# A change to a kernel

A Trainium2 kernel in raw Bass. Each change is traced through the code before it is run; then its result is given, and at the end why.

## The inputs

From the reference program:

~~~python
kernel_name = 'mk_gps_d1_gnn_r8_8fad8c'
~~~

The reference program's inputs, by name, type and shape:

~~~text
x: float32 [6250, 256]
src: int32 [200000]
dst: int32 [200000]
L0_gnn_W0: float32 [256, 256]
L0_gnn_att_src0: float32 [4, 64]
L0_gnn_att_dst0: float32 [4, 64]
L0_gnn_bias0: float32 [256]
L0_gnn_ln_g0: float32 [256]
L0_gnn_ln_b0: float32 [256]
L0_gnn_W1: float32 [256, 256]
L0_gnn_att_src1: float32 [4, 64]
L0_gnn_att_dst1: float32 [4, 64]
L0_gnn_bias1: float32 [256]
L0_gnn_ln_g1: float32 [256]
L0_gnn_ln_b1: float32 [256]
L0_gnn_W2: float32 [256, 256]
L0_gnn_att_src2: float32 [1, 256]
L0_gnn_att_dst2: float32 [1, 256]
L0_gnn_bias2: float32 [256]
L0_gnn_ln_g2: float32 [256]
L0_gnn_ln_b2: float32 [256]
L0_mix_Wqkv: float32 [768, 256]
L0_mix_ln1_g: float32 [256]
L0_mix_ln1_b: float32 [256]
L0_mix_W1: float32 [256, 256]
L0_mix_b1: float32 [256]
L0_mix_W2: float32 [256, 256]
L0_mix_b2: float32 [256]
L0_mix_ln2_g: float32 [256]
L0_mix_ln2_b: float32 [256]
L0_ffn_gamma: float32 [256]
L0_ffn_beta: float32 [256]
L0_ffn_Wr: float32 [256, 8]
L0_ffn_br: float32 [8]
L0_ffn_W1: float32 [8, 256, 512]
L0_ffn_b1: float32 [8, 512]
L0_ffn_W2: float32 [8, 512, 256]
L0_ffn_b2: float32 [8, 256]
~~~

## The kernel

This version passes the check below. Parts that the changes do not touch are left out, as marked.

~~~python
from contextlib import ExitStack
import concourse.bass as bass
from concourse import mybir
F32 = mybir.dt.float32
BF16 = mybir.dt.bfloat16
I32 = mybir.dt.int32
ALU = mybir.AluOpType
ACT = mybir.ActivationFunctionType
AX = mybir.AxisListType
P = 128
N = 6250
C = 256
# ... lines 13 to 16 left out
H = 4
D = C // H
RW = C + H
GE = 2 * P
TG = -(-E // GE)
WG = 8
WS = 2 * WG
NW = 4 * (-(-(TG + NB - 1) // (4 * WG)))
# ... lines 25 to 27 left out
BIG = float(2.0 ** 120)
SLOPE = 0.2
LN_EPS = 1e-5
RING = 4
ROWS_SEEN = "a node block is at most NB - 1, as the walk clamps it"
class Chain:
    def __init__(self, eng, sem, base=0):
        self.eng, self.sem, self.base, self.n = eng, sem, base, 0
    def add(self, ins):
        ins.then_inc(self.sem, 1)
        self.n += 1
    def wait(self):
        self.eng.wait_ge(self.sem, self.base + self.n)
    def link(self, ins):
        self.add(ins)
        self.wait()
def wait_apart(eng, sem, value, passed):
    eng.wait_ge(sem, value)
    eng.sem_inc(passed, 1)
class Phase:
# ... lines 48 to 57 left out
    def sb(self, name, shape, dt=F32):
        return self.ctx.enter_context(self.nc.sbuf_tensor(f"{self.name}_{name}", shape, dt))
    def ps(self, name, shape, dt=F32):
        return self.ctx.enter_context(self.nc.psum_tensor(f"{self.name}_{name}", shape, dt))
    def sem(self, name):
        self.sems.append(self.nc.alloc_semaphore(f"{self.name}_{name}"))
        return self.sems[-1]
    def block(self):
        return self.ctx.enter_context(self.nc.Block())
def prepare_walk(nc, src, dst, st, dr):
    pad_rows = TG + 1
    with Phase(nc, "walk") as ph:
# ... lines 70 to 79 left out
        grp = ph.sb("grp", [P, GC])
        grpI = ph.sb("grpI", [P, GC], I32)
        blk = ph.sb("blk", [P, GC])
        row_blk = ph.sb("row_blk", [P, GC * P])
# ... lines 84 to 89 stand in the diff
        Sf = ph.sb("Sf", [P, GC, 2, P])
        rel = ph.sb("rel", [P, GC, 2, P])
        last = ph.sb("last", [P, GC, 2, P])
        rst = ph.sb("rst", [P, GC, 2, P], BF16)
        ps_row = ph.ps("ps_row", [P, 2, 512])
        ps_col = ph.ps("ps_col", [P, 512])
        ps_tr = ph.ps("ps_tr", [P, 4, 512])
# ... lines 97 to 116 left out
        flat = dr["dst_pad"].rearrange("t e -> (t e)")
        flat_s = dr["src_pad"].rearrange("t e -> (t e)")
        @block.sync
        def _(sp):
# ... lines 121 to 124 left out
            for n, to in enumerate((flat, flat_s)):
                sp.dma_start(to[E:pad_rows * GE].rearrange("(a b) -> a b", a=1), pad[:, n, :]).then_inc(pads_in, 16)
# ... lines 127 to 139 left out
        def _(g):
# ... lines 141 to 149 left out
            g.memset(st["ident"][:, :], 0.0).then_inc(pool, 1)
# ... lines 151 to 159 left out
            for c in range(GC):
                g.indirect_dma_start(Dg[:, c, :, :].rearrange("p a b -> p (a b)"), None, dr["dst_pad"],
                                     bass.IndirectOffsetOnAxis(grpI[:, c:c + 1], 0)).then_inc(dst_rows, 16)
                g.indirect_dma_start(Sg[:, c, :, :].rearrange("p a b -> p (a b)"), None, dr["src_pad"],
                                     bass.IndirectOffsetOnAxis(grpI[:, c:c + 1], 0)).then_inc(src_rows, 16)
        @block.vector
        def _(v):
# ... lines 167 to 184 left out
            ch.link(v.tensor_tensor(blk[:, :], iota_gp[:, :], grp[:, :], ALU.subtract))
            ch.link(v.tensor_scalar(blk[:, :], blk[:, :], float(NB - 1), float(P), ALU.min, ALU.mult))
            for c in range(2):
                ch.add(v.tensor_tensor(row_blk[:, c * rowT:(c + 1) * rowT], iota_g[:, c * rowT:(c + 1) * rowT],
                                       ps_row[:, c, 0:rowT], ALU.subtract))
            ch.wait()
            ch.link(v.tensor_scalar(row_blk[:, 0:NG], row_blk[:, 0:NG], float(NB - 1), None, ALU.min))
# ... lines 192 to 197 stand in the diff
            ch.link(v.tensor_copy(st["words"][:, :], wordS[:, :]))
            v.wait_ge(dst_rows, 16 * GC)
            v.wait_ge(src_rows, 16 * GC)
            ch.add(v.tensor_copy(Df[:, :, :, :], Dg[:, :, :, :]))
# ... lines 202 to 204 left out
            ch.wait()
            for c in range(GC):
                v.tensor_scalar(rel[:, c, :, :], Df[:, c, :, :], blk[:, c:c + 1], None, ALU.subtract).then_inc(rows_ready, 1)
            v.tensor_tensor(last[:, :, :, 0:P - 1], Df[:, :, :, 0:P - 1], Df[:, :, :, 1:P], ALU.not_equal).then_inc(rows_ready, 1)
            v.wait_ge(rows_ready, 2 + GC)
            v.tensor_scalar(rst[:, :, :, 1:P], last[:, :, :, 0:P - 1], -BIG, None, ALU.mult).then_inc(reset_ready, 1)
            for c in range(GC):
                n = min(P, NG - c * P)
                v.wait_ge(turned, c + 1)
                for m, t in enumerate(("srcT", "relT", "lastT")):
# ... lines 215 to 259 left out
def node_phase(nc, layer, st, io, dr):
    first, final = layer == 0, layer == 3
    acc, ADM, own = st["acc"], st["ADM"], st["own"]
    with Phase(nc, f"node{layer}") as ph:
# ... lines 264 to 281 left out
        tu = ph.sb("tu", [P, 2, NB * H])
        lr = ph.sb("lr", [P, 2, NB * H])
# ... lines 284 to 289 left out
        consts = ph.sem("consts")
# ... lines 291 to 320 left out
        def by_head(ap):
            return ap.rearrange("p (h f) -> p h f", h=H)
# ... lines 323 to 361 left out
        def _(g):
            g.memset(att[:, :, :], 0.0).then_inc(att_clear, 1)
            g.memset(eps[:, :], LN_EPS).then_inc(consts, 1)
            if first:
                g.memset(acc[:, :, :], 0.0).then_inc(consts, 1)
            def step(i, half, last):
                b = 2 * i + half
                g.wait_ge(h_ready, b + 2)
                to = "x2" if final else "h"
                g.dma_start(padded_rows(dr[to], i, half), Hn[:, half, :]).then_inc(h_out[half], 16)
# ... lines 372 to 375 left out
            if not first and not final:
                g.memset(acc[:, :, :], 0.0).then_inc(consts, 1)
# ... lines 378 to 383 left out
        def _(v):
            v.sem_inc(h_ready, 1)
            c0 = Chain(v, pre)
            if not final:
# ... lines 388 to 390 left out
                for k in range(2):
                    for n in range(2):
                        sc = psS[:, k * 2 * H + n * H:k * 2 * H + (n + 1) * H]
                        if n:
                            v.tensor_copy(Wx[:, k, RW:RW + H], sc).then_inc(wx_ready, 1)
                        else:
                            v.tensor_copy(by_head(Wx[:, k, 0:RW])[:, :, D], sc).then_inc(wx_ready, 1)
                    v.tensor_copy(head_view(Wx[:, k, 0:RW]), by_head(W[:, k, :])).then_inc(wx_ready, 1)
            if not first:
# ... lines 400 to 407 left out
                sums = acc[:, :, :].rearrange("p b (h f) -> p b h f", h=H)[:, :, :, D]
# ... lines 409 to 434 left out
            def finish(i, half, last):
# ... lines 436 to 445 left out
                if first:
                    v.tensor_scalar(hn, o, mv[:, half, 0:1], rstd[:, half, :], ALU.subtract, ALU.mult).then_inc(h_ready, 1)
# ... lines 448 to 469 left out
        def _(a):
            a.wait_ge(consts, 1 + first)
            if not final:
                for s in (hT_ready, ext_ready):
                    a.sem_inc(s, 2)
            if not first:
                a.wait_ge(pre, 4)
                a.activation(es[:, :, :], tu[:, 0, :].rearrange("p (b h) -> p b h", h=H), ACT.Exp).then_inc(es_ready, 1)
# ... lines 478 to 481 left out
            def step(i, half, last):
# ... lines 483 to 489 left out
                a.activation(hT[:, half, :, :].rearrange("p a b -> p (a b)"), psA[half][:, 0:C], ACT.Copy).then_inc(hT_ready, 1)
# ... lines 491 to 497 left out
                a.activation(ext[:, half, :], psB[half][:, 0:RW], ACT.Copy).then_inc(ext_ready, 1)
            over_tiles(a, step)
        @block.tensor
        def _(pe):
            if final:
                return
            pe.sem_inc(turned, 2)
            pe.sem_inc(projected, 2)
# ... lines 506 to 517 left out
            def step(i, half, last):
# ... lines 519 to 521 left out
                for k in range(2):
                    mm = pe.transpose(psA[half][:, k * P:(k + 1) * P], Hn[:, half, k * P:(k + 1) * P], st["ident"][:, :])
                mm.then_inc(turned, 1)
                pe.wait_ge(hT_ready, b + 3)
                pe.wait_ge(ext_ready, b + 1)
                for k in range(2):
                    mm = pe.matmul(psB[half][:, 0:RW + H], hT[:, half, k, :], Wx[:, k, :], start=(k == 0), stop=(k == 1))
                mm.then_inc(projected, 1)
# ... lines 530 to 562 stand in the diff
        score_ready = ph.sem("score_ready")
        score_turned = ph.sem("score_turned")
        ran = ph.sem("ran")
        run_turned = ph.sem("run_turned")
        lastv_ready = ph.sem("lastv_ready")
# ... lines 568 to 575 stand in the diff
        fd_ready = ph.sem("fd_ready")
        fade_ready = ph.sem("fade_ready")
# ... lines 578 to 590 stand in the diff
        def ghj(ap):
# ... lines 592 to 603 stand in the diff
            for g in range(WG):
                b = nc.s_assert_within(b, 0, NB - 1, skip_runtime_bounds_check_because=ROWS_SEEN)
                yield b
                if g < WG - 1:
                    b = eng.snap(b + ((word >> (6 + g)) & 1))
        @block.sync
        def _(sp):
            def step(i, r, last):
                w = 4 * i + r
                sp.wait_ge(ran, w + 1)
                sp.dma_start(reset[:, r, :], dr["reset"].rearrange("g h j e -> (g h j) e")[bass.ds(w * S3, S3), :]
# ... lines 615 to 617 left out
        def _(g):
            def step(i, r, last):
                w = 4 * i + r
                g.wait_ge(index_ready, w + 1)
                wait_apart(g, summed, WG * (w + 1), passed_pool)
                for s in range(WS):
                    g.indirect_dma_start(G[r][:, s, :], None, dr["rows"],
                                         bass.IndirectOffsetOnAxis(index[r][:, s:s + 1], 0)).then_inc(gathered[r], 16)
            over_windows(g, step)
# ... lines 627 to 651 stand in the diff
                a.wait_ge(faded, w)
# ... lines 653 to 682 stand in the diff
                pe.wait_ge(ran, w + 1 + RING)
                wait_apart(pe, lastv_ready, w, passed)
                pe.transpose(ps_s[:, 256:256 + S3], run[:, :], ident[0:S3, 0:S3]).then_inc(run_turned, 1)
# ... lines 686 to 804 stand in the diff
                v.tensor_tensor(g4[:, :, 0:D], g4[:, :, 0:D], g4[:, :, D:D + 1].broadcast_to([P, 4 * H, D]), ALU.mult
# ... lines 806 to 880 stand in the diff
        mv = ph.sb("mv", [P, NB, 2])
        sd = ph.sb("sd", [P, NB])
        rstd = ph.sb("rstd", [P, NB])
        eps = ph.sb("eps", [P, 1])
# ... lines 885 to 894 left out
        def tile(t, b):
            return t[:, bass.ds(b, 1), :].rearrange("p a c -> p (a c)")
        @block.sync
        def _(sp):
            if gain is not None:
                for n, vec in enumerate((gain, offset)):
# ... lines 901 to 910 left out
        def _(v):
# ... lines 912 to 919 left out
            if gain is None:
                with v.Fori(0, NB) as b:
                    v.tensor_scalar(tile(buf, b), tile(buf, b), tile(mv, b)[:, 0:1], rstd[:, bass.ds(b, 1)],
                                    ALU.subtract, ALU.mult).then_inc(scaled, 1)
            else:
                v.wait_ge(vecs_in, 32)
                with v.Fori(0, NB) as b:
                    v.scalar_tensor_tensor(out=tile(buf, b), in0=tile(buf, b), scalar=tile(mv, b)[:, 0:1],
                                           in1=vecs[:, 0, :], op0=ALU.subtract, op1=ALU.mult).then_inc(centred, 1)
                v.wait_ge(centred, NB)
                with v.Fori(0, NB) as b:
                    v.scalar_tensor_tensor(out=tile(buf, b), in0=tile(buf, b), scalar=rstd[:, bass.ds(b, 1)],
                                           in1=vecs[:, 1, :], op0=ALU.mult, op1=ALU.add).then_inc(scaled, 1)
            v.wait_ge(scaled, NB)
def move_tiles(nc, name, to, of):
    with Phase(nc, name) as ph:
# ... lines 936 to 941 left out
        def _(v):
            if len(of.shape) == 2 and of.shape[0] == N:
                v.memset(to[:, NB - 1, :], 0.0).then_inc(cleared, 1)
        @block.sync
        def _(sp):
            if len(of.shape) == 2 and of.shape[0] == N:
                full = (NB - 1) * P
                sp.dma_start(to[:, 0:NB - 1, :], of[0:full, :].rearrange("(b p) c -> p b c", p=P)).then_inc(moved, 16)
                sp.wait_ge(cleared, 1)
                sp.dma_start(to[0:TAIL, NB - 1, :], of[full:N, :]).then_inc(moved, 16)
                sp.wait_ge(moved, 32)
            else:
                sp.dma_start(rows(to, 0, NB), rows(of, 0, NB)).then_inc(moved, 16)
# ... lines 955 to 957 left out
GH = P // M_D
def turn_weights(nc, name, w_dram, out, ident):
    rows = w_dram.shape[0]
    with Phase(nc, name) as ph:
        w = ph.sb("w", [P, rows // P, C])
        ps = [ph.ps(f"ps{k}", [P, 512]) for k in range(2)]
# ... lines 964 to 996 left out
        mm = pe.transpose(ps[:, k * P:(k + 1) * P], stage[:, half, k * P:(k + 1) * P], ident[:, :])
    return mm
def mix_keys(nc, st, XN, WT, KV):
    ident = st["ident"]
    VW = P + 2
    with Phase(nc, "keys") as ph:
# ... lines 1003 to 1030 left out
        def _(pe):
            for s in (turned, kv_ready, outer):
                pe.sem_inc(s, 2)
            pe.wait_ge(ones_set, 1)
            def keys_values(b, half):
                pe.wait_ge(staged, b + 1)
                pe.wait_ge(xT_ready, b + 1)
                turn_tile(pe, stage, half, psA[half], ident).then_inc(turned, 1)
# ... lines 1039 to 1065 left out
        def _(a):
            a.sem_inc(xT_ready, 2)
            a.sem_inc(v_ready, 2)
            a.wait_ge(ones_set, 1)
            def step(i, half, last):
# ... lines 1071 to 1073 left out
                a.activation(xs[:, half, :], psA[half][:, 0:C], ACT.Copy).then_inc(xT_ready, 1)
# ... lines 1075 to 1104 left out
def mix_queries(nc, st, XN, WT, KV):
    ident = st["ident"]
    with Phase(nc, "queries") as ph:
# ... lines 1108 to 1125 left out
        chain = ph.sem("chain")
# ... lines 1127 to 1174 left out
        def _(v):
# ... lines 1176 to 1185 left out
            def result(b, half):
# ... lines 1187 to 1193 left out
                for g in range(2):
                    ins = v.tensor_tensor(t[:, half, g * P:(g + 1) * P].rearrange("p (h m) -> p h m", h=GH),
# ... lines 1196 to 1210 left out
def mix_mlp(nc, st, io, XN, W1T, W2T):
    ident = st["ident"]
    with Phase(nc, "mlp") as ph:
# ... lines 1214 to 1230 left out
        added = ph.sem("added")
# ... lines 1232 to 1241 left out
        def _(pe):
            for s in (turned, hidden, y_ready):
                pe.sem_inc(s, 2)
            def up(b, half):
# ... lines 1246 to 1255 left out
            def down(b, half):
# ... lines 1257 to 1270 left out
        def _(a):
# ... lines 1272 to 1279 left out
            def step(i, half, last):
# ... lines 1281 to 1285 left out
                for g in range(2):
                    ins = a.activation(hs[:, half, g * P:(g + 1) * P], psH[half][:, g * P:(g + 1) * P], ACT.Gelu,
# ... lines 1288 to 1309 left out
def route(nc, st, io, XN, xT, wts):
    ident, iota = st["ident"], st["iota"]
    with Phase(nc, "route") as ph:
# ... lines 1313 to 1317 left out
        top = ph.sb("top", [P, NB, 8])
# ... lines 1319 to 1335 left out
        chain = ph.sem("chain")
# ... lines 1337 to 1378 left out
        def _(v):
            v.sem_inc(biased, 2)
# ... lines 1381 to 1387 left out
            for b in range(NB):
                v.max(top[:, b, :], lg[:, b, :]).then_inc(topped, 1)
            v.wait_ge(topped, NB)
            for b in range(NB):
                v.max_index(topi[:, b, :], top[:, b, :], lg[:, b, :]).then_inc(found, 1)
            v.tensor_tensor(gap[:, :], top[:, :, 1], top[:, :, 0], ALU.subtract).then_inc(gap_ready, 1)
# ... lines 1394 to 1404 left out
            ch.wait()
            for k in range(2):
                ch.add(v.tensor_tensor(pick[:, k, :, :], pick[:, k, :, :], w[:, :, k:k + 1].broadcast_to([P, NB, EX]), ALU.mult))
            ch.wait()
            ch.link(v.tensor_tensor(wts[:, :, :], pick[:, 0, :, :], pick[:, 1, :, :], ALU.add))
def experts(nc, st, io, xT, wts, dr, out):
    ident = st["ident"]
    with Phase(nc, "experts") as ph:
# ... lines 1413 to 1438 left out
        R = EX + 1
# ... lines 1440 to 1460 left out
        def _(g):
            g.sem_inc(stored, 2)
            def step(i, half, nt):
                q = 2 * i + half
                g.wait_ge(w_turned, q + 1)
                g.tensor_copy(wst[:, 0:nt, :], wts[:, bass.ds(q * GT, nt), :]).then_inc(staged, 1)
# ... lines 1467 to 1473 left out
                g.sem_inc(stored, 1)
            over_groups(g, step)
        @block.tensor
        def _(pe):
            pe.sem_inc(w_turned, 1)
            pe.sem_inc(y_ready, 1)
            pe.wait_ge(w1_in, 16 * (EX + 1))
            pe.wait_ge(w2_in, 16 * (EX + 1))
            def step(i, half, nt):
# ... lines 1483 to 1485 left out
                def up(e):
# ... lines 1487 to 1494 left out
                def down(e):
# ... lines 1496 to 1518 left out
        def _(a):
            a.sem_inc(gelu_ready, HC)
            a.wait_ge(w1_in, 16 * (EX + 1))
            def step(i, half, nt):
# ... lines 1523 to 1527 left out
                a.activation(wT[:, 0:nt * P], psH[0][0:EX, 0:nt * P], ACT.Copy).then_inc(wT_ready, 1)
# ... lines 1529 to 1537 left out
        def _(v):
            v.sem_inc(y_read, 1)
            def step(i, half, nt):
# ... lines 1541 to 1544 left out
                for e in range(-1, EX):
                    for t in range(nt):
                        v.wait_ge(y_ready, y0 + (e + 1) * nt + t + 1)
                        y = Y[:, half, t, :]
                        if e < 0:
                            ins = v.tensor_tensor(y, psY[t][:, 0:C], X2[:, half, t, :], ALU.add)
                        else:
                            v.wait_ge(y_read, y0 + e * nt + t + 1)
                            ins = v.scalar_tensor_tensor(out=y, in0=psY[t][:, 0:C],
                                                         scalar=wts[:, bass.ds(q * GT + t, 1), e:e + 1].rearrange("p a b -> p (a b)"),
                                                         in1=y, op0=ALU.mult, op1=ALU.add)
                        ins.then_inc(y_read, 1)
            over_groups(v, step)
def build(nc, io, out):
    def dram(name, shape, dt=F32):
        return nc.dram_tensor(name, shape, dt, kind="Internal").ap()
    dr = {"src_pad": dram("src_pad", (TG + 1, GE), I32), "dst_pad": dram("dst_pad", (TG + 1, GE), I32),
          "reset": dram("reset", (NG, H, 2, P), BF16), "rows": dram("rows", (NPAD, RW)),
          "h": dram("h", (NPAD, C)), "mix": dram("mix", (NPAD, C)), "x2": dram("x2", (NPAD, C))}
    with ExitStack() as ctx:
        def sb(name, shape, dt=F32):
            return ctx.enter_context(nc.sbuf_tensor(name, shape, dt))
        st = {"ident": sb("ident", [P, P]), "iota": sb("iota", [P, P])}
        with ExitStack() as inner:
            def sbi(name, shape, dt=F32):
                return inner.enter_context(nc.sbuf_tensor(name, shape, dt))
# ... lines 1571 to 1576 stand in the diff
                WT = mx.enter_context(nc.sbuf_tensor("WT", [P, 2, 3 * C], F32))
                W1T = mx.enter_context(nc.sbuf_tensor("W1T", [P, 2, C], F32))
                W2T = mx.enter_context(nc.sbuf_tensor("W2T", [P, 2, C], F32))
                KV = mx.enter_context(nc.sbuf_tensor("KV", [P, 2, P + GH], F32))
                turn_weights(nc, "turn_qkv", io["mix_Wqkv"], WT, st["ident"])
                turn_weights(nc, "turn_w1", io["mix_W1"], W1T, st["ident"])
                turn_weights(nc, "turn_w2", io["mix_W2"], W2T, st["ident"])
# ... lines 1584 to 1591 left out
            st["acc"] = sbi("acc", [P, NB, RW])
            st["ADM"] = sbi("ADM", [P, NB, 2 * H])
            st["own"] = sbi("own", [P, NB, H])
# ... lines 1595 to 1625 left out
~~~

## The check

Each version is built for the chip and then run in the instruction-level simulator with its race detector on. The run must end, and the outputs must be finite and agree with the reference within bounds. A version can fail by a data race, a semaphore race, a deadlock, NaN or inf, wrong values, a read of memory that it has not written, or a refusal by the build. The simulator fills memory that was never written with NaN and refuses most reads of bytes that still belong to an earlier tile.

## Change 1, to the kernel above

~~~diff
--- before.py
+++ after.py
@@ -84,6 +84,7 @@
         wordF = ph.sb("wordF", [P, NW, WG])
         wordS = ph.sb("wordS", [P, NW])
         pow2 = ph.sb("pow2", [P, WG])
+        rise = ph.sb("rise", [P, NW, WG])
         Dg = ph.sb("Dg", [P, GC, 2, P], I32)
         Sg = ph.sb("Sg", [P, GC, 2, P], I32)
         Df = ph.sb("Df", [P, GC, 2, P])
@@ -192,6 +193,15 @@
             rb = row_blk[:, 0:NG].rearrange("p (w g) -> p w g", g=WG)
             ch.add(v.tensor_copy(wordF[:, :, 0:1], rb[:, :, 0:1]))
             ch.link(v.tensor_tensor(wordF[:, :, 1:WG], rb[:, :, 1:WG], rb[:, :, 0:WG - 1], ALU.subtract))
+            ch.link(v.tensor_scalar(rise[:, :, 1:WG], wordF[:, :, 1:WG], -BIG, None, ALU.mult))
+            for h in range(H):
+                up = st["rises"][:, :, 0, h * WG:(h + 1) * WG]
+                down = st["rises"][:, :, 1, h * WG:(h + 1) * WG]
+                ch.add(v.tensor_copy(up[:, :, 1:WG], rise[:, :, 1:WG]))
+                for n in range(1, WG):
+                    ch.add(v.tensor_copy(down[:, :, n:n + 1], rise[:, :, WG - n:WG - n + 1]))
+                for to in (up, down):
+                    ch.add(v.memset(to[:, :, 0:1], -BIG))
             ch.link(v.tensor_tensor(wordF[:, :, 1:WG], wordF[:, :, 1:WG],
                                     pow2[:, 1:WG].unsqueeze(1).broadcast_to([P, NW, WG - 1]), ALU.mult))
             ch.link(v.tensor_reduce(wordS[:, :], wordF[:, :, :], AX.X, ALU.add))
@@ -530,33 +540,45 @@
             over_tiles(pe, step)
 def edge_phase(nc, layer, st, dr):
     acc, ADM, ident, iota = st["acc"], st["ADM"], st["ident"], st["iota"]
-    srcT, relT, lastT, words = (st[n] for n in ("srcT", "relT", "lastT", "words"))
+    srcT, relT, lastT, words, rises = (st[n] for n in ("srcT", "relT", "lastT", "words", "rises"))
     S3 = WS * H
+    GH4 = WG * H
+    BANKS = 4
     with Phase(nc, f"edges{layer}") as ph:
         G = [ph.sb(f"G{r}", [P, WS, RW]) for r in range(RING)]
         index = [ph.sb(f"index{r}", [P, WS], I32) for r in range(RING)]
         reset = ph.sb("reset", [S3, RING, P], BF16)
+        identb = ph.sb("identb", [P, P], BF16)
+        OHb = [ph.sb(f"OHb{k}", [P, WS, P], BF16) for k in range(2)]
         OH = [ph.sb(f"OH{k}", [P, WS, P]) for k in range(2)]
-        OHT = [ph.sb(f"OHT{k}", [P, WS, P]) for k in range(2)]
+        OHT = ph.sb("OHT", [P, WS, P], BF16)
         score = [ph.sb(f"score{k}", [P, S3]) for k in range(2)]
         run = ph.sb("run", [S3, P])
-        lastv = ph.sb("lastv", [P, WS, H + 1])
+        masked = ph.sb("masked", [P, S3])
+        rest = ph.sb("rest", [P, S3])
+        lastv = ph.sb("lastv", [P, 3, WS, 8], BF16)
         absent = ph.sb("absent", [P, WS])
         seg = ph.sb("seg", [P, WS, H])
-        segm = ph.sb("segm", [P, WG, H])
-        adv = ph.sb("adv", [P, S3])
-        tu = ph.sb("tu", [P, 2, S3])
-        lr = ph.sb("lr", [P, 2, S3])
+        here = ph.sb("here", [P, H, WG])
+        before = ph.sb("before", [P, H, WG])
+        after = ph.sb("after", [P, H, WG])
+        node = [ph.sb(f"node{k}", [P, WG, 2 * H]) for k in range(2)]
+        top = ph.sb("top", [P, WG, H])
+        logit = ph.sb("logit", [P, WG + 1, H])
+        fin = ph.sb("fin", [P, WG + 1, 2 * H])
+        rest2 = ph.sb("rest2", [P, WG * 2 * H])
+        parts = ph.sb("parts", [P, 3, WG, 2 * H], BF16)
+        tu = ph.sb("tu", [P, S3])
+        lr = ph.sb("lr", [P, S3])
         diff = ph.sb("diff", [P, S3])
-        old = ph.sb("old", [P, 2, H])
-        fl = ph.sb("fl", [P, 2, H])
         fd = ph.sb("fd", [P, H])
         fade = ph.sb("fade", [P, H])
         ps_s = ph.ps("ps_s", [P, 512])
-        ps_t = [ph.ps(f"ps_t{k}", [P, 512]) for k in range(2)]
-        ps_seg = ph.ps("ps_seg", [P, WS, 8])
-        ps_ad = ph.ps("ps_ad", [P, WS, 8])
-        ps_o = [ph.ps(f"ps_o{k}", [P, 512]) for k in range(2)]
+        ps_t = [ph.ps(f"ps_t{k}", [P, 1024], BF16) for k in range(2)]
+        ps_small = ph.ps("ps_small", [P, 2, WS, 8])
+        ps_seg, ps_ad = ps_small[:, 0, :, :], ps_small[:, 1, :, :]
+        ps_o = [ph.ps(f"ps_o{k}", [P, 512]) for k in range(BANKS)]
+        consts = ph.sem("consts")
         index_ready = ph.sem("index_ready")
         gathered = [ph.sem(f"gathered{r}") for r in range(RING)]
         reset_in = [ph.sem(f"reset_in{r}") for r in range(RING)]
@@ -568,8 +590,12 @@
         oh_ready = ph.sem("oh_ready")
         oh_turned = ph.sem("oh_turned")
         oht_ready = ph.sem("oht_ready")
+        ohf_ready = ph.sem("ohf_ready")
+        node_ready = ph.sem("node_ready")
         seg_ready = ph.sem("seg_ready")
-        max_ready = ph.sem("max_ready")
+        top_ready = ph.sem("top_ready")
+        top_kept = ph.sem("top_kept")
+        parts_ready = ph.sem("parts_ready")
         ad_ready = ph.sem("ad_ready")
         diff_ready = ph.sem("diff_ready")
         weights_ready = ph.sem("weights_ready")
@@ -578,13 +604,10 @@
         weighed = ph.sem("weighed")
         summed = ph.sem("summed")
         added = ph.sem("added")
-        chain_a = ph.sem("chain_a")
-        chain_m = ph.sem("chain_m")
-        chain_f = ph.sem("chain_f")
-        chain_d = ph.sem("chain_d")
+        faded = ph.sem("faded")
+        chain = ph.sem("chain")
         passed = ph.sem("passed")
         passed_pool = ph.sem("passed_pool")
-        faded = ph.sem("faded")
         block = ph.block()
         def by_head(ap):
             return ap.rearrange("p s (h f) -> p s h f", h=H)
@@ -592,12 +615,16 @@
             return ap.rearrange("p (g j) h -> p g h j", j=2)
         def as_ghj(ap):
             return ap.rearrange("p (g h j) -> p g h j", h=H, j=2)
+        def row(ap, b):
+            return ap[:, bass.ds(b, 1), :].rearrange("p a h -> p (a h)")
         def over_windows(eng, step):
             with eng.Fori(0, NW // RING - 1) as i:
                 for r in range(RING):
                     step(i, r, False)
             for r in range(RING):
                 step(NW // RING - 1, r, r == RING - 1)
+        def exists(i, r, ahead):
+            return not isinstance(i, int) or r + ahead < RING
         def blocks_of(eng, w):
             word = eng.value_load(words[0:1, bass.ds(w, 1)], min_val=0, max_val=64 * 2 ** (WG - 1) - 1)
             b = eng.snap(word & 63)
@@ -627,25 +654,41 @@
         @block.scalar
         def _(a):
             a.sem_inc(oht_ready, 2)
-            a.sem_inc(score_ready, 2)
             def make_index(w, r, i):
                 if i is not None:
                     a.wait_ge(gathered[r], 16 * WS * i)
                 a.activation(index[r][:, :], srcT[:, bass.ds(w * WG, WG), :].rearrange("p g j -> p (g j)"), ACT.Copy
                              ).then_inc(index_ready, 1)
-            def first_stage(w, i, r):
-                k = r % 2
-                for c in range(4):
-                    a.wait_ge(oh_turned, 4 * w + c + 1)
+            def copy_onehots(w, r):
+                for c in range(2):
+                    a.wait_ge(oh_turned, 2 * w + c + 1)
                     if c == 0:
                         a.wait_ge(ad_ready, w + 1)
-                    a.activation(OHT[k][:, 4 * c:4 * c + 4, :].rearrange("p s e -> p (s e)"), ps_t[c % 2][:, :], ACT.Copy
+                    a.activation(OHT[:, 8 * c:8 * c + 8, :].rearrange("p s e -> p (s e)"), ps_t[c][:, :], ACT.Copy
                                  ).then_inc(oht_ready, 1)
+                a.wait_ge(summed, WG * w + WG * (RING - 1))
+                for c in range(2):
+                    a.activation(OH[r % 2][:, 8 * c:8 * c + 8, :], OHb[r % 2][:, 8 * c:8 * c + 8, :], ACT.Copy
+                                 ).then_inc(ohf_ready, 1)
+            def copy_scores(w, i, r):
                 a.wait_ge(gathered[r], 16 * WS * (i + 1))
                 a.wait_ge(diff_ready, w + 1)
-                a.activation(as_ghj(score[k][:, :]), ghj(by_head(G[r][:, :, :])[:, :, :, D]), ACT.Copy
+                a.activation(as_ghj(score[r % 2][:, :]), ghj(by_head(G[r][:, :, :])[:, :, :, D]), ACT.Copy
                              ).then_inc(score_ready, 1)
-            def weigh(w, r):
+            def load_node(w, r):
+                for g, b in enumerate(blocks_of(a, w)):
+                    if g == 0:
+                        a.wait_ge(top_kept, WG * w + 1)
+                    ins = a.activation(node[r % 2][:, g, :], row(ADM, b), ACT.Copy)
+                ins.then_inc(node_ready, 1)
+            def keep_top(w):
+                for g, b in enumerate(blocks_of(a, w)):
+                    if g == 0:
+                        a.wait_ge(top_ready, w + 1)
+                    else:
+                        a.wait_ge(top_kept, WG * w + g + 1)
+                    a.activation(row(ADM[:, :, H:2 * H], b), top[:, g, :], ACT.Copy).then_inc(top_kept, 1)
+            def exponentials(w, r):
                 a.wait_ge(diff_ready, w + 3)
                 a.activation(ghj(by_head(G[r][:, :, :])[:, :, :, D]), as_ghj(diff[:, :]), ACT.Exp).then_inc(weights_ready, 1)
                 a.wait_ge(fd_ready, w + 1)
@@ -653,30 +696,42 @@
                 a.activation(fade[:, :], fd[:, :], ACT.Exp).then_inc(fade_ready, 1)
             for r in range(RING):
                 make_index(r, r, None)
-            first_stage(0, 0, 0)
-            weigh(0, 0)
+            a.sem_inc(top_kept, 1)
+            load_node(0, 0)
+            copy_onehots(0, 0)
+            copy_scores(0, 0, 0)
+            exponentials(0, 0)
+            copy_scores(1, 0, 1)
+            keep_top(0)
+            load_node(1, 1)
             def step(i, r, last):
                 w = 4 * i + r
                 n = (r + 1) % RING
                 if not isinstance(i, int):
                     make_index(w + RING, r, i + 1)
-                if not last:
-                    first_stage(w + 1, i + (r + 1) // RING, n)
-                    weigh(w + 1, n)
+                if last:
+                    return
+                copy_onehots(w + 1, n)
+                exponentials(w + 1, n)
+                if exists(i, r, 2):
+                    copy_scores(w + 2, i + (r + 2) // RING, (r + 2) % RING)
+                keep_top(w + 1)
+                if exists(i, r, 2):
+                    load_node(w + 2, r)
             over_windows(a, step)
         @block.tensor
         def _(pe):
             pe.sem_inc(summed, WG * RING)
-            pe.sem_inc(ad_ready, 2)
-            def turn_onehots(w, r):
-                for c in range(4):
-                    pe.wait_ge(oh_ready, 4 * w + c + 1)
-                    pe.wait_ge(oht_ready, 4 * w + c + 1)
-                    for s in range(4):
-                        mm = pe.transpose(ps_t[c % 2][:, s * P:(s + 1) * P], OH[r % 2][:, 4 * c + s, :], ident[:, :])
-                    mm.then_inc(oh_turned, 1)
+            pe.sem_inc(ad_ready, 1)
+            pe.wait_ge(consts, 3)
+            def turn_onehots(w, r, c):
+                pe.wait_ge(oh_ready, 4 * w + 2 * c + 2)
+                pe.wait_ge(oht_ready, 2 * w + c + 1)
+                for s in range(8):
+                    mm = pe.transpose(ps_t[c][:, s * P:(s + 1) * P], OHb[r % 2][:, 8 * c + s, :], identb[:, :])
+                mm.then_inc(oh_turned, 1)
             def turn_scores(w, r):
-                pe.wait_ge(score_ready, w + 3)
+                pe.wait_ge(score_ready, w + 1)
                 wait_apart(pe, ran, w + RING, passed)
                 pe.transpose(ps_s[0:S3, 0:P], score[r % 2][:, :], ident[:, :]).then_inc(score_turned, 1)
             def turn_run(w):
@@ -686,119 +741,130 @@
             def segments(w, r):
                 pe.wait_ge(lastv_ready, w + 1)
                 for s in range(WS):
-                    mm = pe.matmul(ps_seg[:, s, 0:H + 1], OH[r % 2][:, s, :], lastv[:, s, :], start=True, stop=True)
+                    for k in range(3):
+                        mm = pe.matmul(ps_seg[:, s, 0:H + 1], OHb[r % 2][:, s, :], lastv[:, k, s, 0:H + 1],
+                                       start=(k == 0), stop=(k == 2))
                 mm.then_inc(seg_ready, 1)
             def spread(w, r):
-                for g, b in enumerate(blocks_of(pe, w)):
-                    if g == 0:
-                        pe.wait_ge(oht_ready, 4 * w + 6)
-                        pe.wait_ge(max_ready, w + 1)
-                        pe.wait_ge(diff_ready, w + 2)
-                    for j in range(2):
-                        s = 2 * g + j
-                        mm = pe.matmul(ps_ad[:, s, :], OHT[r % 2][:, s, :],
-                                       ADM[:, bass.ds(b, 1), :].rearrange("p a x -> p (a x)"), start=True, stop=True)
+                pe.wait_ge(oht_ready, 2 * w + 4)
+                pe.wait_ge(parts_ready, w + 1)
+                for s in range(WS):
+                    for k in range(3):
+                        mm = pe.matmul(ps_ad[:, s, :], OHT[:, s, :], parts[:, k, s // 2, :],
+                                       start=(k == 0), stop=(k == 2))
                 mm.then_inc(ad_ready, 1)
             def sums(w, r, groups):
                 for g in groups:
+                    if g % 4 == 0:
+                        pe.wait_ge(ohf_ready, 2 * w + g // 4 + 1)
                     if g % 2 == 0:
                         pe.wait_ge(weighed, 4 * w + g // 2 + 1)
                     pe.wait_ge(added, WG * w + g + 1)
                     for j in range(2):
-                        mm = pe.matmul(ps_o[g % 2][:, 0:RW], OH[r % 2][:, 2 * g + j, :], G[r][:, 2 * g + j, :],
+                        mm = pe.matmul(ps_o[g % BANKS][:, 0:RW], OH[r % 2][:, 2 * g + j, :], G[r][:, 2 * g + j, :],
                                        start=(j == 0), stop=(j == 1))
                     mm.then_inc(summed, 1)
-            turn_onehots(0, 0)
+            turn_onehots(0, 0, 0)
+            turn_onehots(0, 0, 1)
             turn_scores(0, 0)
             turn_run(0)
             segments(0, 0)
             spread(0, 0)
+            turn_onehots(1, 1, 0)
+            turn_onehots(1, 1, 1)
+            turn_scores(1, 1)
             def step(i, r, last):
                 w = 4 * i + r
                 n = (r + 1) % RING
-                sums(w, r, range(0, 2))
-                if not last:
-                    turn_onehots(w + 1, n)
-                    turn_scores(w + 1, n)
-                sums(w, r, range(2, 5))
                 if not last:
                     turn_run(w + 1)
-                sums(w, r, range(5, 6))
+                sums(w, r, range(0, 1))
                 if not last:
                     segments(w + 1, n)
-                sums(w, r, range(6, WG))
+                sums(w, r, range(1, 3))
                 if not last:
                     spread(w + 1, n)
+                sums(w, r, range(3, 6))
+                if exists(i, r, 2):
+                    turn_onehots(w + 2, r, 0)
+                sums(w, r, range(6, WG))
+                if exists(i, r, 2):
+                    turn_onehots(w + 2, r, 1)
+                    turn_scores(w + 2, r)
             over_windows(pe, step)
         @block.vector
         def _(v):
             v.sem_inc(ran, RING)
             v.sem_inc(diff_ready, 2)
-            v.sem_inc(added, 2)
-            def onehots(w, r, c):
-                v.wait_ge(summed, WG * w + WG * (RING - 1))
+            v.sem_inc(added, BANKS)
+            v.tensor_copy(identb[:, :], ident[:, :]).then_inc(consts, 1)
+            v.memset(lastv[:, :, :, :], 0.0).then_inc(consts, 1)
+            v.memset(fin[:, :, :], 0.0).then_inc(consts, 1)
+            v.wait_ge(consts, 3)
+            def onehots(w, r, c, again=True):
+                if again and c == 0:
+                    v.wait_ge(ohf_ready, 2 * (w - 2) + 2)
                 rel = relT[:, bass.ds(w * WG + 2 * c, 2), :].rearrange("p g j -> p (g j)")
-                v.tensor_tensor(OH[r % 2][:, 4 * c:4 * c + 4, :], iota[:, :].unsqueeze(1).broadcast_to([P, 4, P]),
+                v.tensor_tensor(OHb[r % 2][:, 4 * c:4 * c + 4, :], iota[:, :].unsqueeze(1).broadcast_to([P, 4, P]),
                                 rel.unsqueeze(2).broadcast_to([P, 4, P]), ALU.is_equal).then_inc(oh_ready, 1)
+            STEPS = 21
+            def split(ch, x, to, left):
+                ch.link(v.tensor_copy(to[0], x))
+                ch.link(v.tensor_tensor(left, x, to[0], ALU.subtract))
+                ch.link(v.tensor_copy(to[1], left))
+                return v.tensor_tensor(to[2], left, to[1], ALU.subtract)
             def scan(w, i, r):
                 v.wait_ge(score_turned, w + 1)
                 v.wait_ge(reset_in[r], 16 * (i + 1))
                 v.wait_ge(run_turned, w)
                 v.tensor_tensor_scan(run[:, :], reset[:, r, :], ps_s[0:S3, 0:P], -BIG, ALU.add, ALU.max).then_inc(ran, 1)
-            def last_values(w):
+                return Chain(v, chain, STEPS * w)
+            def last_values(w, ch):
                 v.wait_ge(run_turned, w + 1)
                 v.wait_ge(seg_ready, w)
                 ls = lastT[:, bass.ds(w * WG, WG), :]
-                v.tensor_copy(lastv[:, :, H], ls.rearrange("p g j -> p (g j)")).then_inc(chain_a, 1)
-                for h in range(H):
-                    ins = v.tensor_tensor(lastv[:, :, h].rearrange("p (g j) -> p g j", j=2),
-                                          as_ghj(ps_s[:, 256:256 + S3])[:, :, h, :], ls, ALU.mult)
-                    ins.then_inc(*((lastv_ready, 1) if h == H - 1 else (chain_a, 1)))
-            def segment_max(w):
-                ch = Chain(v, chain_a, (H + 2) * w + H)
+                ch.add(v.tensor_copy(lastv[:, 0, :, H], ls.rearrange("p g j -> p (g j)")))
+                ch.link(v.tensor_tensor(as_ghj(masked[:, :]), as_ghj(ps_s[:, 256:256 + S3]),
+                                        ls.unsqueeze(2).broadcast_to([P, WG, H, 2]), ALU.mult))
+                split(ch, as_ghj(masked[:, :]), [ghj(lastv[:, k, :, 0:H]) for k in range(3)],
+                      as_ghj(rest[:, :])).then_inc(lastv_ready, 1)
+            def node_terms(w, r, ch):
+                v.wait_ge(node_ready, w + 1)
+                nd = node[r % 2]
+                ch.add(v.tensor_tensor(logit[:, WG, :], nd[:, 0, 0:H], nd[:, 0, H:2 * H], ALU.add))
+                ch.add(v.tensor_copy(fin[:, 0:WG, 0:H], nd[:, :, 0:H]))
+            def maxima(w, r, ch):
                 v.wait_ge(seg_ready, w + 1)
                 ch.link(v.tensor_scalar(absent[:, :], ps_seg[:, :, H], 1.0, BIG, ALU.subtract, ALU.mult))
                 ch.link(v.tensor_tensor(seg[:, :, :], ps_seg[:, :, 0:H], absent[:, :].unsqueeze(2).broadcast_to([P, WS, H]), ALU.add))
-                assert ch.n == 2
-            def block_row(ap, b):
-                return ap[:, bass.ds(b, 1), :].rearrange("p a h -> p (a h)")
-            def maxima_begin(w, b):
-                ch = Chain(v, chain_m, (WG + 5) * w)
-                pair = seg[:, :, :].rearrange("p (g j) h -> p g j h", j=2)
-                ch.add(v.tensor_tensor(old[:, 0, :], block_row(ADM[:, :, H:2 * H], b), block_row(ADM[:, :, 0:H], b), ALU.add))
-                ch.link(v.tensor_tensor(segm[:, :, :], pair[:, :, 0, :], pair[:, :, 1, :], ALU.max))
-                return ch
-            def maximum(g, b, ch):
-                if g > 0:
-                    ch.wait()
-                ms = block_row(ADM[:, :, H:2 * H], b)
-                ins = v.tensor_tensor(ms, ms, segm[:, g, :], ALU.max)
-                if g == WG - 1:
-                    ins.then_inc(max_ready, 1)
-                else:
-                    ch.add(ins)
-            def fading(w, b):
-                ch = Chain(v, chain_f, 2 * w)
-                v.wait_ge(max_ready, w + 1)
-                ch.link(v.tensor_tensor(old[:, 1, :], block_row(ADM[:, :, H:2 * H], b), block_row(ADM[:, :, 0:H], b), ALU.add))
-                ch.link(v.scalar_tensor_tensor(out=fl[:, :, :], in0=old[:, :, :], scalar=SLOPE, in1=old[:, :, :],
+                pair = seg[:, :, :].rearrange("p (g j) h -> p h g j", j=2)
+                ch.link(v.tensor_tensor(here[:, :, :], pair[:, :, :, 0], pair[:, :, :, 1], ALU.max))
+                ch.link(v.tensor_tensor(here[:, :, :], here[:, :, :], node[r % 2][:, :, H:2 * H].rearrange("p g h -> p h g"), ALU.max))
+                flat = [t[:, :, :].rearrange("p h g -> p (h g)") for t in (here, before, after)]
+                rise = [rises[:, bass.ds(w, 1), k, :].rearrange("p a x -> p (a x)") for k in range(2)]
+                ch.add(v.tensor_tensor_scan(flat[1], rise[0], flat[0], -BIG, ALU.add, ALU.max))
+                ch.link(v.tensor_tensor_scan(flat[2][:, ::-1], rise[1], flat[0][:, ::-1], -BIG, ALU.add, ALU.max))
+                v.wait_ge(top_kept, WG * w + 1)
+                v.tensor_tensor(top[:, :, :].rearrange("p g h -> p h g"), before[:, :, :], after[:, :, :], ALU.max).then_inc(top_ready, 1)
+                v.wait_ge(top_ready, w + 1)
+            def greatest(w, r, ch):
+                ch.link(v.tensor_tensor(logit[:, 0:WG, :], top[:, :, :], node[r % 2][:, :, 0:H], ALU.add))
+                ch.link(v.scalar_tensor_tensor(out=fin[:, :, H:2 * H], in0=logit[:, :, :], scalar=SLOPE, in1=logit[:, :, :],
                                                op0=ALU.mult, op1=ALU.max))
+                x = fin[:, 0:WG, :]
+                split(ch, x, [parts[:, k, :, :] for k in range(3)],
+                      rest2[:, :].rearrange("p (g x) -> p g x", g=WG)).then_inc(parts_ready, 1)
                 v.wait_ge(fade_ready, w)
-                v.tensor_tensor(fd[:, :], fl[:, 0, :], fl[:, 1, :], ALU.subtract).then_inc(fd_ready, 1)
-            def spread_terms(w, r):
-                ch = Chain(v, chain_m, (WG + 5) * w + WG + 1)
-                v.wait_ge(ad_ready, w + 3)
-                ad, ms = ghj(ps_ad[:, :, 0:H]), ghj(ps_ad[:, :, H:2 * H])
-                ch.add(v.tensor_copy(as_ghj(adv[:, :]), ad))
-                ch.link(v.tensor_tensor(as_ghj(tu[:, 0, :]), as_ghj(score[r % 2][:, :]), ad, ALU.add))
-                ch.link(v.tensor_tensor(as_ghj(tu[:, 1, :]), ms, as_ghj(adv[:, :]), ALU.add))
-                ch.link(v.scalar_tensor_tensor(out=lr[:, :, :], in0=tu[:, :, :], scalar=SLOPE, in1=tu[:, :, :],
+                v.tensor_tensor(fd[:, :], fin[:, WG, H:2 * H], fin[:, 0, H:2 * H], ALU.subtract).then_inc(fd_ready, 1)
+            def spread_terms(w, r, ch):
+                v.wait_ge(ad_ready, w + 2)
+                ch.link(v.tensor_tensor(as_ghj(tu[:, :]), as_ghj(score[r % 2][:, :]), ghj(ps_ad[:, :, 0:H]), ALU.add))
+                ch.link(v.scalar_tensor_tensor(out=lr[:, :], in0=tu[:, :], scalar=SLOPE, in1=tu[:, :],
                                                op0=ALU.mult, op1=ALU.max))
-                assert ch.n == 4
                 v.wait_ge(weights_ready, w)
-                v.tensor_tensor(diff[:, :], lr[:, 0, :], lr[:, 1, :], ALU.subtract).then_inc(chain_d, 1)
-                v.wait_ge(chain_d, w + 1)
+                ch.link(v.tensor_tensor(as_ghj(diff[:, :]), as_ghj(lr[:, :]), ghj(ps_ad[:, :, H:2 * H]), ALU.subtract))
                 v.tensor_scalar(diff[:, :], diff[:, :], 0.0, None, ALU.min).then_inc(diff_ready, 1)
+                assert ch.n == STEPS, ch.n
             def weigh(w, r, c):
                 v.wait_ge(weights_ready, w + 1)
                 g4 = G[r][:, 4 * c:4 * c + 4, :].rearrange("p s (h f) -> p (s h) f", h=H)
@@ -806,75 +872,54 @@
                                 ).then_inc(weighed, 1)
             def fade_sums(w, b):
                 v.wait_ge(fade_ready, w + 1)
-                v.wait_ge(added, WG * w + 2)
-                a = block_row(acc, b).rearrange("p (h f) -> p h f", h=H)
+                v.wait_ge(added, WG * w + BANKS)
+                a = row(acc, b).rearrange("p (h f) -> p h f", h=H)
                 v.tensor_tensor(a, a, fade[:, :].unsqueeze(2).broadcast_to([P, H, D + 1]), ALU.mult).then_inc(faded, 1)
             def add(w, g, b):
                 v.wait_ge(summed, WG * w + g + 1 + WG * RING)
                 if g == 0:
                     v.wait_ge(faded, w + 1)
                 else:
-                    v.wait_ge(added, WG * w + g + 2)
-                a = block_row(acc, b)
-                v.tensor_tensor(a, a, ps_o[g % 2][:, 0:RW], ALU.add).then_inc(added, 1)
+                    v.wait_ge(added, WG * w + g + BANKS)
+                a = row(acc, b)
+                v.tensor_tensor(a, a, ps_o[g % BANKS][:, 0:RW], ALU.add).then_inc(added, 1)
             for w in range(2):
                 for c in range(4):
-                    onehots(w, w, c)
-            scan(0, 0, 0)
-            last_values(0)
-            segment_max(0)
-            for g, b in enumerate(blocks_of(v, 0)):
-                if g == 0:
-                    b0 = b
-                    ch = maxima_begin(0, b)
-                maximum(g, b, ch)
-            fading(0, b0)
-            spread_terms(0, 0)
+                    onehots(w, w, c, False)
+            ch = scan(0, 0, 0)
+            last_values(0, ch)
+            node_terms(0, 0, ch)
+            maxima(0, 0, ch)
+            greatest(0, 0, ch)
+            spread_terms(0, 0, ch)
             def step(i, r, last):
                 w = 4 * i + r
                 n = (r + 1) % RING
-                more = not (isinstance(i, int) and r >= 2)
+                if not last:
+                    ch = scan(w + 1, i + (r + 1) // RING, n)
                 weigh(w, r, 0)
+                if not last:
+                    last_values(w + 1, ch)
+                    node_terms(w + 1, n, ch)
                 weigh(w, r, 1)
+                if not last:
+                    maxima(w + 1, n, ch)
+                    greatest(w + 1, n, ch)
                 this = blocks_of(v, w)
                 b = next(this)
                 fade_sums(w, b)
                 add(w, 0, b)
+                weigh(w, r, 2)
                 add(w, 1, next(this))
-                weigh(w, r, 2)
-                add(w, 2, next(this))
+                if not last:
+                    spread_terms(w + 1, n, ch)
                 weigh(w, r, 3)
-                add(w, 3, next(this))
-                if not last:
-                    scan(w + 1, i + (r + 1) // RING, n)
-                add(w, 4, next(this))
-                if not last:
-                    last_values(w + 1)
-                add(w, 5, next(this))
-                if not last:
-                    segment_max(w + 1)
-                add(w, 6, next(this))
-                b = next(this)
-                if last:
-                    add(w, 7, b)
-                    return
-                following = blocks_of(v, w + 1)
-                b0 = next(following)
-                ch = maxima_begin(w + 1, b0)
-                maximum(0, b0, ch)
-                add(w, 7, b)
-                for g, b in enumerate(following, 1):
-                    maximum(g, b, ch)
-                fading(w + 1, b0)
-                if more:
-                    onehots(w + 2, r, 0)
-                    onehots(w + 2, r, 1)
-                spread_terms(w + 1, n)
-                if more:
-                    onehots(w + 2, r, 2)
-                    onehots(w + 2, r, 3)
+                for g in range(2, WG):
+                    add(w, g, next(this))
+                    if g < 6 and exists(i, r, 2):
+                        onehots(w + 2, r, g - 2)
             over_windows(v, step)
-            v.wait_ge(added, WG * NW + 2)
+            v.wait_ge(added, WG * NW + BANKS)
 def normalize_tiles(nc, name, buf, gain, offset):
     with Phase(nc, name) as ph:
         stats = ph.sb("stats", [P, NB, 6])
@@ -1571,6 +1616,7 @@
             for n in ("srcT", "relT", "lastT"):
                 st[n] = sbi(n, [P, NG, 2])
             st["words"] = sbi("words", [P, NW], I32)
+            st["rises"] = sbi("rises", [P, NW, 2, H * WG], BF16)
             prepare_walk(nc, io["src"], io["dst"], st, dr)
             with ExitStack() as mx:
                 XN = mx.enter_context(nc.sbuf_tensor("XN", [P, NB, C], F32))
~~~

### Trace

1. Hunks, in order.
- Walk: new `rise`; vector writes `st["rises"]` (BF16) on the chain.
- Edge buffers: BF16 `identb`, `OHb[2]`, one `OHT`, split tiles `lastv` and `parts`, `node[2]`, `top`, `fin`. PSUM: BF16 `ps_t`, `ps_seg` and `ps_ad` inside `ps_small`, four `ps_o`.
- Semaphores: new `consts`, `ohf_ready`, `node_ready`, `top_ready`, `top_kept`, `parts_ready`, one `chain`.
- Helpers `row`, `exists`.
- Scalar: `copy_onehots`, `copy_scores`, `load_node`, `keep_top`; the base of `score_ready` goes.
- Tensor: base of `ad_ready` 2 to 1, three-part matmuls, new order.
- Vector: base of `added` 4, `split`, two scans, new order.
- `build`: allocates `rises`.

2. Walk. `rise` is linked before the copies read it and before `wordF` is multiplied in place. Columns 1 to 7 come from copies and column 0 from the memset, for all four heads in both directions, so every byte of `rises` is written. Reversed position n is group 7-n; the boundary to group 8-n is `rise[8-n]`, which `down[n]` holds.

3. PSUM space: `ps_s` 1 bank, `ps_t` 2 x 2048 B, `ps_small` 1024 B, `ps_o` 4: eight banks of eight. The allocator is not printed; `ps_small` is the only tensor short of a bank. The transposes write BF16 from BF16, which the Trainium skill, "PSUM — Partial Sum Buffer", allows; runs of 128 are even and aligned. The SBUF total cannot be formed, since `E` and `NB` are left out; the one-hot tiles shrink from 32 KiB to 28 KiB.

4. Do `ps_seg` and `ps_ad` collide in their shared bank? The same page makes two engines in one bank an error even on disjoint columns.
- `segments(w)` waits `lastv_ready >= w+1`. Both `ps_ad` reads of `spread_terms(w-1)` are `ch.link` and precede `last_values(w)`.
- `maxima(w)` reads after `seg_ready >= w+1`, both reads linked. `spread(w)` waits `parts_ready >= w+1`, raised later in `greatest(w)`.
- `spread_terms(w)` waits `ad_ready >= w+2`: base 1 plus w+1 spreads.
The engines alternate strictly, and this covers the removed `diff_ready` wait. Each group k = 0, 1, 2 ends before the next `start`, so no open sum loses its bits.

5. Bank `ps_s`. `turn_scores(w+2)` follows `segments(w+1)`, whose wait `lastv_ready >= w+2` lies behind the linked read of columns 256 onward. In the prologue `turn_scores(1)` follows `segments(0)`. `score_ready >= w+1` matches base 0. `copy_scores(w)` waits `diff_ready >= w+1`, base 2, so window w-2 has released `score`.

6. One-hot tiles.
- `turn_onehots(w, c)`: `oht_ready >= 2w+c+1` means 2w+c-1 copies, the copy of (w-1, c). For w=1 the values are 3 and 4.
- Single `OHT`: `ad_ready >= w+1` means `spread(w-1)` is done; `spread(w)` waits 2w+4, both copies.
- `OHb`: `onehots(w+2)` waits `ohf_ready >= 2w+2`; `segments(w)` was awaited in `maxima(w)`; the transposes precede the scalar copies through `oh_turned`.
- `OH`: `summed >= 8w+24`, base 32, means windows up to w-2 are summed; `sums` waits `ohf_ready` 2w+1 at g=0 and 2w+2 at g=4.
- `identb`, `lastv` and `fin` are set before `consts >= 3`; `lastv[:, 1:3, :, H]` stays zero.

7. `ADM`, `node`, `top`. `top_kept` has base 1. `load_node(w)` waits 8w+1 (1, 9, 17), the end of `keep_top(w-1)`. Each write in `keep_top` waits for the one before, which orders repeated blocks. `keep_top(w)` overwrites rows that `load_node(w)` read, ordered through `node_ready` and `top_ready`. `maxima(w)` rewrites `top` after `top_kept >= 8w+1`. `node[w%2]` was last read in `greatest(w-2)`, linked before `top_ready` reaches w. Only the last of the eight copies in `load_node` raises `node_ready`; the PSUM page calls the scalar queue strict FIFO and does not state the completion order, so a small doubt stays.

8. Chain count: `last_values` 2+3 = 5, `node_terms` 2, `maxima` 6, `greatest` 2+3 = 5, `spread_terms` 3. The sum is 21, equal to `STEPS`, so the assert holds and the bases 0, 21, 42 line up.

9. Unchained vector instructions. The `fd` subtraction reads `fin[:, :, H:2*H]`, and `greatest(w+1)` rewrites it before `fade_sums(w)`. Is it ordered? `exponentials(w)` waits `fd_ready >= w+1` and precedes `load_node(w+1)`, and `node_terms(w+1)` waits `node_ready >= w+2`. That path orders it, in the prologue too. The last instruction of each `split` is covered by `seg_ready >= w` for `lastv` and `rest`, and by the `ad_ready` wait for `parts` and `rest2`. `diff` is rewritten after `weights_ready >= w`.

10. `ps_o`. `sums` waits `added >= 8w+g+1`, base 4, so add g-4 has left bank g%4. `add` waits 8w+g+4, the previous add; `fade_sums` waits 8w+4; the end value is 8·NW+4.

11. Progress in a middle step w.
- Vector `scan(w+1)` needs `turn_scores(w+1)` from the earlier tensor step; `node_terms(w+1)` needs `load_node(w+1)` from the earlier scalar step.
- `segments(w+1)` sits behind sum 0, which needs `weigh(w, 0)`, issued before `maxima`.
- `spread(w+1)` sits behind sums 1 and 2, needing `weighed` 4w+2, issued before `spread_terms`, and `copy_onehots(w+1)`, needing transposes, sums and spread of the earlier step.
- `turn_onehots(w+2, 0)` needs the one-hots after adds 2 and 3, whose sums come earlier on the tensor queue; c=1 needs adds 4 and 5. Sums 6 and 7 need `weighed` 4w+4 and adds 2 and 3.
- `turn_scores(w+2)` needs `copy_scores(w+2)`, behind `exponentials(w+1)`, which needs `diff_ready` w+4 and `faded` w+1, both from this vector step.
- Tail: `exists` drops the w+2 work for r = 2, 3 on all three engines; `keep_top(NW-1)` runs at r=2.
No cycle forms.

12. Values. Three BF16 parts carry 24 significand bits, and one-hot matmuls add them in fp32. The forward and backward scans give the maximum over all groups of one block, the value that the old serial `maximum` left in `ADM`. `fd` is the old minus the new leaky logit of group 0, as before. The smallest scan term is -2^121, finite. The initial `ADM` values are written in lines left out.

13. Operands. Each vector instruction has at most one PSUM input and three free dimensions. New forms are the reversed slices `[:, ::-1]` in the scan and `blocks_of` on the scalar engine; the Trainium skill does not say whether the builder takes them.

14. Weighing. No printed line gives a certain fault. The riskiest new access is the shared bank `ps_small`, closed by `pe.wait_ge(parts_ready, w + 1)` and `pe.wait_ge(lastv_ready, w + 1)`. What remains possible is a refusal over the reversed scan or space, then a race report on `load_node`. The forecast is a pass.

Verdict before the run: it passes the check (chance of passing: 70 in 100).

### Result

The version passed the check.

## Why change 1 passed

A near version failed with a data race:

~~~text
RaceCondition: Single-core race (core 0)
WRITE(ADM) without proper synchronization with prior op WRITE(ADM) which is Activation instruction #710, but this WRITE is only synchronized with Activation instructions through #706.
Prior Instruction I-3135 : ACT Activation out=[dt.float32@ADM_set:R[Activation_tmp_3133][[392, 128], [1, 4]]] in=[dt.float32@edges0_top_set:[[32, 128], [1, 4]], 0, 1, 0] func=ActivationFunctionType.Copy 
Current Instruction I-3150 : ACT Activation out=[dt.float32@ADM_set:R[Activation_tmp_3148][[392, 128], [1, 4]]] in=[dt.float32@edges0_top_set+4:[[32, 128], [1, 4]], 0, 1, 0] func=ActivationFunctionType.Copy 
~~~

From that version to this one:

~~~diff
--- before.py
+++ after.py
@@ -677,13 +677,16 @@
                              ).then_inc(score_ready, 1)
             def load_node(w, r):
-                a.wait_ge(top_kept, w + 1)
                 for g, b in enumerate(blocks_of(a, w)):
+                    if g == 0:
+                        a.wait_ge(top_kept, WG * w + 1)
                     ins = a.activation(node[r % 2][:, g, :], row(ADM, b), ACT.Copy)
                 ins.then_inc(node_ready, 1)
             def keep_top(w):
-                a.wait_ge(top_ready, w + 1)
                 for g, b in enumerate(blocks_of(a, w)):
-                    ins = a.activation(row(ADM[:, :, H:2 * H], b), top[:, g, :], ACT.Copy)
-                ins.then_inc(top_kept, 1)
+                    if g == 0:
+                        a.wait_ge(top_ready, w + 1)
+                    else:
+                        a.wait_ge(top_kept, WG * w + g + 1)
+                    a.activation(row(ADM[:, :, H:2 * H], b), top[:, g, :], ACT.Copy).then_inc(top_kept, 1)
             def exponentials(w, r):
                 a.wait_ge(diff_ready, w + 3)
@@ -842,5 +845,5 @@
                 ch.add(v.tensor_tensor_scan(flat[1], rise[0], flat[0], -BIG, ALU.add, ALU.max))
                 ch.link(v.tensor_tensor_scan(flat[2][:, ::-1], rise[1], flat[0][:, ::-1], -BIG, ALU.add, ALU.max))
-                v.wait_ge(top_kept, w + 1)
+                v.wait_ge(top_kept, WG * w + 1)
                 v.tensor_tensor(top[:, :, :].rearrange("p g h -> p h g"), before[:, :, :], after[:, :, :], ALU.max).then_inc(top_ready, 1)
                 v.wait_ge(top_ready, w + 1)
~~~

The easiest place to break is the write-back in `keep_top`. In `blocks_of`, `b + ((word >> (6 + g)) & 1)` leaves `b` unchanged when the bit is 0, so neighbouring groups can write one `ADM` row.

The near version issued its eight copies with one increment on the last. The message names two of them: I-3135 reads `edges0_top_set` at offset 0 and I-3150 at `+4`, so g = 0 and g = 1 (H = 4), both writing `ADM` at a register offset. The rule comes from the message: the later write needs a wait that reaches Activation instruction #710, and it reaches only #706; a shared queue does not count.

This version increments `top_kept` on every copy and puts `a.wait_ge(top_kept, WG * w + g + 1)` before each later one. With base 1, w = 0, g = 1 waits for 2, the end of copy 0. `load_node` and `maxima` wait `WG * w + 1` (1, 9, 17), the end of `keep_top(w-1)`.

The earlier kernel chained its `ADM` updates with `ch.wait()` in `maximum`.

The two scans give groups of one block equal `top` values, so harm on a chip from the near version is unclear (not run).

The trace in hindsight. Step 7 decided it: "Each write in `keep_top` waits for the one before". Steps 4 and 8 recount correctly (`STEPS` 21, `ad_ready` w+2).

Step 11 holds as well: sum 2 waits for `weighed` 4w+2, which `weigh(w, r, 1)` raises before `spread_terms`.

The result settles, for the build and simulator, the reversed scan, `blocks_of` on the scalar engine, the space, and the single `node_ready` increment in `load_node`. Step 3 (allocator, SBUF total) and step 12 (initial `ADM`) rested on left-out lines.

To carry over. When a change moves writes with a register-held row index into a loop on one engine, check whether the index can repeat and whether each write waits for the completion of the one before. Then recount every other wait on that semaphore for the new number of increments.
